# A change to a kernel

A Trainium2 kernel in raw Bass. Each change is traced through the code before it is run; then its result is given, and at the end why.

## The inputs

From the reference program:

~~~python
kernel_name = 'mk_decoder_postln_d1_seqx_r8_0bb897'
~~~

The reference program's inputs, by name, type and shape:

~~~text
x: float32 [8, 256, 128]
ctx_1024: float32 [8, 1601, 128]
L0_attn_Wq: float32 [128, 128]
L0_attn_Wk: float32 [128, 128]
L0_attn_Wv: float32 [128, 128]
L0_attn_Wp: float32 [128, 128]
L0_attn_pos_emb_k: float32 [256, 8]
L0_xattn_Wq: float32 [128, 128]
L0_xattn_Wk: float32 [128, 128]
L0_xattn_Wv: float32 [128, 128]
L0_xattn_Wo: float32 [128, 128]
L0_ffn_Wr: float32 [128, 8]
L0_ffn_W1: float32 [8, 128, 512]
L0_ffn_W2: float32 [8, 512, 128]
~~~

## The kernel

This version passes the check below. Parts that the changes do not touch are left out, as marked.

~~~python
import concourse.bass as bass
from concourse import mybir
from contextlib import ExitStack
def decoder_layer(nc, x, ctx_in, w_self, pos_emb, w_cross, w_router, w1, w2, out):
    f32, bf16, i32 = mybir.dt.float32, mybir.dt.bfloat16, mybir.dt.int32
    ALU = mybir.AluOpType
    ACT = mybir.ActivationFunctionType
    AX = mybir.AxisListType.X
    P = 128
    B, S, D = x.shape
    TK = ctx_in.shape[1]
    HD = pos_emb.shape[1]
    H = D // HD
    R = pos_emb.shape[0] // 2
    E, _, FF = w1.shape
    ST = S // P
    TT = -(-TK // P)
# ... lines 18 to 23 left out
    G = 4
    HG = H // G
    NP = 3
    KR = NP * NP * HD
    KM = KR + NP
    V1 = HD + 1
    LAG = 6
    SLOTS = -(-TT // 2)
    BLK = SLOTS * H
# ... lines 33 to 40 left out
    def use(s, k, name, arg=0):
        uses.append((s, k, name, arg))
    for s in range(16):
        for k in range(SLOTS):
            if s == 0 and k in (1, 3, 5):
                use(s, k, ("xT", "qk", "v")[k // 2])
            if s == 1 and 1 <= k <= 4:
                use(s, k, "ctxT", k - 1)
            if 5 <= s <= 12 and k == 0:
                use(s, k, "pv", s - 5)
            if 2 <= s <= 5:
                for n in ((0, 1) if k == 0 else (k + 1,)):
                    use(s, k, "qe", (s - 2) * 8 + n)
            if 4 <= s <= 11:
                if k in (1, 2):
                    use(s, k, "sc", 2 * (s - 4) + k - 1)
                if k in (4, 5):
# ... lines 58 to 69 stand in the diff
    slot_uses = {}
    for s, k, n, a in uses:
        slot_uses.setdefault((s, k), []).append((n, a))
    ctx = ExitStack()
    with ctx:
        def sb(name, shape, dt=f32):
            return ctx.enter_context(nc.sbuf_tensor(name, shape, dt))
        def sem(name):
            return ctx.enter_context(nc.semaphore(name))
        d_sq = nc.dram_tensor("d_sq", (B, NP, NP, HD, H, S), bf16).ap()
        d_sk = nc.dram_tensor("d_sk", (B, NP, HD, H, S), bf16).ap()
        d_q = nc.dram_tensor("d_q", (B, NP, NP, HD, H, S), bf16).ap()
        d_k = nc.dram_tensor("d_k", (B, NP, HD, H, TP), bf16).ap()
        d_m = nc.dram_tensor("d_m", (B, NP, H, ST, P), bf16).ap()
        d_e = nc.dram_tensor("d_e", (NP, HD, 4 * P), bf16).ap()
        d_rel = nc.dram_tensor("d_rel", (G, ST, P, HG * RW), f32).ap()
        d_disp = nc.dram_tensor("d_disp", (E * CAP, D), f32).ap()
        d_eout = nc.dram_tensor("d_eout", (E * CAP, D), f32).ap()
        ident = sb("ident", [P, P])
        ones_bf = sb("ones_bf", [P, P], bf16)
        upper = sb("upper", [P, P], bf16)
# ... lines 91 to 95 left out
        wraw = bias_raw[:, 0:8 * D].rearrange("p (w d) -> p w d", w=8)
        zeros = bias_raw[:, 8 * D:13 * D]
        etab = bias_raw[0:HD, 13 * D:17 * D]
        etmp = bias_raw[0:HD, 17 * D:21 * D]
        epart = bias_raw[0:HD, 21 * D:27 * D].bitcast(bf16).rearrange("p (c r) -> p c r", c=NP)
        wT = sb("wT", [P, 8, D])
        WQ, WK, WV, WP, XQ, XK, XV, XO = range(8)
        wr = sb("wr", [P, E])
        posr = sb("posr", [P, 2, HD])
        estack = sb("estack", [KR, 4 * P], bf16)
# ... lines 106 to 112 stand in the diff
        qe = sb("qe", [P, ST, HG * RW])
        zp = sb("zp", [P, 2, ST, S])
# ... lines 115 to 137 stand in the diff
        qs = sb("qs", [KM, H, S], bf16)
        vb = sb("vb", [P, G, TT, HG, V1])
        mx4 = sb("mx4", [P, H, ST, NCH])
        nmx = sb("nmx", [P, H, ST])
        m32 = sb("m32", [HG * ST, P])
# ... lines 143 to 150 stand in the diff
        mv2 = sb("mv2", [P, ST, 2])
        rs2 = sb("rs2", [P, ST])
        x2 = sb("x2", [P, ST, D])
# ... lines 154 to 194 left out
        banks = [ctx.enter_context(nc.psum_tensor(f"bank{i}", [P, 512], f32)) for i in range(8)]
        b_sc = banks[0:2]
        b_mx = banks[2:4]
        b_o = banks[4]
        b_side = banks[5:7]
        b_fin = banks[7]
# ... lines 201 to 215 left out
        s_sqd = sem("self_parts_stored")
        s_sst = sem("self_stacks_loaded")
        s_rel = [[sem(f"relative_scores_stored_{a}{c}") for c in range(ST)] for a in range(2)]
        s_bias = [[sem(f"bias_loaded_{a}{c}") for c in range(ST)] for a in range(2)]
# ... lines 220 to 225 stand in the diff
        s_mv1, s_rs1 = sem("moments1_ready"), sem("deviation1_ready")
        s_mv2, s_rs2 = sem("moments2_ready"), sem("deviation2_ready")
        s_mv3, s_rs3 = sem("moments3_ready"), sem("deviation3_ready")
        s_rch = [sem(f"deviation_step_{i}") for i in range(3)]
        s_qp = sem("q_parts_steps")
        s_qd = sem("q_parts_stored")
        s_kp = sem("k_parts_steps")
        s_kd = sem("k_parts_stored")
# ... lines 234 to 243 left out
        s_md = sem("maxima_parts_stored")
        s_ml = [sem(f"maxima_rows_loaded_{g}") for g in range(G)]
# ... lines 246 to 252 stand in the diff
        s_x2 = sem("x2_ready")
        s_le = sem("router_exp_ready")
# ... lines 255 to 276 left out
        def wait(eng, s, v):
            if isinstance(v, int):
                if v > 0:
                    eng.wait_ge(s, v)
            elif eng.engine in (mybir.EngineType.SP, mybir.EngineType.Pool):
                wait_alone(eng, s, v)
            else:
                eng.wait_ge(s, v)
        class Steps:
            def __init__(self, eng, s, per, alone=False):
                self.eng, self.s, self.per, self.k, self.alone = eng, s, per, 0, alone
            def link(self, b, ins):
                self.k = self.k % self.per + 1
                ins.then_inc(self.s, 1)
                if self.alone and not isinstance(b, int):
                    wait_alone(self.eng, self.s, b * self.per + self.k)
                else:
                    wait(self.eng, self.s, b * self.per + self.k)
# ... lines 295 to 300 left out
        def wait_read(eng, b, name, arg=0):
            wait(eng, *use_read(b, index[(name, arg)]))
        def wait_full(eng, b, name, arg=0):
# ... lines 304 to 306 left out
        def wait_free(eng, b, name, arg=0):
# ... lines 308 to 313 left out
        def run(eng, maxima, attend, finish, side, maxt):
            def period(b, prev=True, cur=True, nxt=True):
                for s in range(H):
                    for k in range(SLOTS):
                        if k == 0 and s == 0 and prev:
                            maxt(b - 1, G - 1)
                        if k == 0 and s in (HG, 2 * HG, 3 * HG) and cur:
                            maxt(b, s // HG - 1)
                        if cur:
                            maxima(b, s, k)
                        if s < LAG and prev:
                            attend(b - 1, H - LAG + s, k)
                        if s >= LAG and cur:
                            attend(b, s - LAG, k)
                        if prev:
                            finish(b - 1, s, k)
                        if nxt:
                            side(b + 1, s, k)
            for s in range(H):
                for k in range(SLOTS):
                    side(0, s, k)
            period(0, prev=False)
            with eng.Fori(1, B - 1) as b:
                period(b)
            period(B - 1, nxt=False)
            period(B, cur=False, nxt=False)
        def nothing(*_):
# ... lines 341 to 347 stand in the diff
            for i, w in enumerate([*w_self, *w_cross]):
                sp.dma_start(wraw[:, i, :], w).then_inc(s_win, 16)
            sp.dma_start(wr[:], w_router).then_inc(s_win, 16)
            sp.dma_start(posr[:], pos_emb.rearrange("(r p) d -> p r d", p=P)).then_inc(s_win, 16)
            wait(sp, s_ep, NPC)
            sp.dma_start(d_e.rearrange("a d r -> d a r"), epart[:]).then_inc(s_ed, 16)
            wait(sp, s_ed, 16)
            for c in range(NP):
                sp.dma_start(estack[c * NP * HD:(c + 1) * NP * HD, :],
# ... lines 357 to 361 left out
            def stacks(b, g, q=True, kv=True):
                wait(sp, s_pv, (b - 1) * BLK + (g + 1) * HG * SLOTS)
                if kv:
                    wait(sp, s_kd, 16 * NP * (b + 1))
# ... lines 366 to 374 left out
                if q:
                    wait(sp, s_qd, 16 * NP * NP * (b + 1))
# ... lines 377 to 379 left out
            def side(b, s, k):
# ... lines 381 to 390 left out
                if (s, k) == (1, 0):
                    wait(sp, s_sqd, 16 * (NP * NP + NP) * (b + 1))
# ... lines 393 to 397 left out
                    for c in range(NP):
                        sp.dma_start(sk[c * NP * HD:(c + 1) * NP * HD].rearrange("r h s -> r (h s)"),
                                     d_sk[bass.ds(b, 1)].rearrange("o a d h s -> (o a d) (h s)")
                                     ).then_inc(s_sst, 16)
                for g in range(G):
# ... lines 403 to 408 left out
                    if (s, k) == ((3, 1), (4, 1), (6, 1), (8, 1))[g]:
                        wait(sp, s_z, ST * (H * b + HG * (g - 1)))
                        for st in range(ST):
                            wait(sp, s_rel[g % 2][st], 16 * (2 * b + g // 2 + 1))
                            sp.dma_start(bias[:, g % 2, st],
# ... lines 414 to 419 stand in the diff
                    if s == 13:
                        stacks(b, 1, q=False)
# ... lines 422 to 427 stand in the diff
                if (s, k) == (5, SLOTS - 1):
                    stacks(b, 3)
                if k == 4 and s in (HG, 2 * HG, 3 * HG):
                    rows(b, s // HG - 1)
# ... lines 432 to 443 stand in the diff
                    e = e2 * 2 + i
                    wait(sp, s_eow, e)
                    sp.dma_start(w1s[:, i, :], w1[bass.ds(e, 1)].rearrange("o d f -> (o d) f")
                                 ).then_inc(s_ew[i], 16)
                    sp.dma_start(w2s[:, i], w2[bass.ds(e, 1)].rearrange("o (t p) d -> p (o t) d", p=P)
                                 ).then_inc(s_ew[i], 16)
                    wait(sp, s_sct, 16 * NTOK)
                    for r in range(NR):
                        n = min(P, CAP - r * P)
                        sp.dma_start(ein[0:n, i, r, :], d_disp[bass.ds(e * CAP + r * P, n), :]
                                     ).then_inc(s_ew[i], 16)
                    wait(sp, s_eo, 2 * (e + 1))
                    for r in range(NR):
                        n = min(P, CAP - r * P)
                        sp.dma_start(d_eout[bass.ds(e * CAP + r * P, n), :], eo[0:n, i, r, :]
# ... lines 459 to 468 left out
        def _(pool):
            nc.gpsimd.memset(ident[:], 0.0).then_inc(s_const, 1)
# ... lines 471 to 484 left out
            def deviation(n, mv, rs, step, done):
                nc.gpsimd.tensor_scalar(rs, mv, EPS, None, ALU.add).then_inc(step, 1)
                wait(pool, step, n + 1)
                nc.gpsimd.tensor_tensor(rs, rs, minus_half[:, 0:rs.shape[1]], ALU.pow).then_inc(done, 1)
            def split(b, src, tmp, part, steps):
                steps.link(b, nc.gpsimd.tensor_copy(part(0), src))
                steps.link(b, nc.gpsimd.tensor_tensor(tmp, src, part(0), ALU.subtract))
                steps.link(b, nc.gpsimd.tensor_copy(part(1), tmp))
                steps.link(b, nc.gpsimd.tensor_tensor(part(2), tmp, part(1), ALU.subtract))
            esteps = Steps(pool, s_ep, NPC)
            wait(pool, s_etab, 6)
            split(0, etab[:], etmp[:], lambda a: epart[:, a, :], esteps)
            self_steps, q_steps = Steps(pool, s_sqp, NPC), Steps(pool, s_qp, NPC)
            k_steps, m_steps = Steps(pool, s_kp, NPC), Steps(pool, s_mp, NPC)
# ... lines 499 to 505 stand in the diff
                            pool.dma_start(d_sq[bass.ds(b, 1), c, a].rearrange("o d h s -> h (o d) s"),
                                           qkp[:, c, 0:S]).then_inc(s_sqd, 16)
                        pool.dma_start(d_sk[bass.ds(b, 1), c].rearrange("o d h s -> h (o d) s"),
                                       qkp[:, c, S:2 * S]).then_inc(s_sqd, 16)
# ... lines 510 to 527 stand in the diff
                                           qp[:, c, :]).then_inc(s_qd, 16)
                    wait(pool, s_x1, 1 * (b + 1))
                    nc.gpsimd.tensor_copy(xall[:, bass.ds(b * ST, ST), :], x1[:]).then_inc(s_x1c, 1)
            def maxt(b, g):
                wait(pool, s_m32, G * b + g + 1)
                wait(pool, s_md, 16 * (G * b + g))
                split(G * b + g, m32[:], mt[:], lambda a: mp[:, a, :], m_steps)
# ... lines 535 to 541 stand in the diff
                    wait(pool, s_disp, b + 1)
                    wait(pool, s_zero, 16 * (E * CAP // (5 * P)))
                    for st in range(ST):
                        nc.gpsimd.indirect_dma_start(
                            out=d_disp, out_offset=bass.IndirectOffsetOnAxis(ap=slot_i[:, st:st + 1], axis=0),
                            in_=x2[:, st, :], in_offset=None, bounds_check=E * CAP - 1,
                            oob_is_err=False).then_inc(s_sct, 16)
                    nc.gpsimd.tensor_copy(xall[:, bass.ds(b * ST, ST), :], x2[:])
                    nc.gpsimd.tensor_copy(slots[:, bass.ds(b * ST, ST)], slot_i[:])
                    nc.gpsimd.tensor_copy(fac[:, bass.ds(b * ST, ST)], fac1[:]).then_inc(s_x2c, 1)
                    wait(pool, s_sct, 16 * ST * (b + 1))
            run(pool, nothing, nothing, finish, side, maxt)
            wait(pool, s_x2c, B)
            wait(pool, s_pv, B * BLK)
# ... lines 556 to 569 left out
        def _(act):
            for w in range(2):
                act.wait_ge(s_wt, w + 1)
                nc.scalar.copy(wT[:, 4 * w:4 * w + 4, :].rearrange("p w d -> p (w d)"),
                               banks[w][:, :]).then_inc(s_wtc, 1)
            def keep(b, name, arg, dst, n):
                bank, read = wait_full(act, b, name, arg)
                nc.scalar.copy(dst, bank[:, 0:n]).then_inc(read, 1)
            def side(b, s, k):
                for name, arg in slot_uses.get((s, k), ()):
# ... lines 580 to 585 stand in the diff
                        if arg < 3:
                            nc.scalar.copy(ctxT[:, arg * 4 * P:(arg + 1) * 4 * P], bank[:, :]).then_inc(read, 1)
                        else:
                            nc.scalar.copy(ctxT[:, (TT - 1) * P:TK], bank[:, OVER:P]).then_inc(read, 1)
                    if name == "kp":
                        keep(b, name, arg, k32[:, C0[arg]:C0[arg + 1]], C0[arg + 1] - C0[arg])
                    if name == "qe":
                        g, st, n = arg // 8, arg % 8 // HG, arg % HG
# ... lines 594 to 605 stand in the diff
                    for st in range(ST):
                        nc.scalar.activation(zp[:, h % 2, st, :], zp[:, h % 2, st, :], ACT.Exp,
                                             bias=snb[:, h, st:st + 1], scale=SCALE).then_inc(s_sp, 1)
            def attend(b, h, k):
                n = b * BLK + h * SLOTS + k
                w = S * min(2, TT - 2 * k)
                act.wait_ge(s_l2, n + 1)
                wait(act, s_pv, n - 1)
# ... lines 614 to 632 stand in the diff
                for i in range(2):
                    e = e2 * 2 + i
                    act.wait_ge(s_et, e + 1)
                    nc.scalar.copy(einT[:, i, :], banks[0][:, 0:CAP]).then_inc(s_etc, 1)
# ... lines 637 to 643 left out
        def _(dve):
            dch, fch = Steps(dve, s_dch, NDC, alone=True), Steps(dve, s_fch, NFC, alone=True)
# ... lines 646 to 650 left out
            nc.vector.memset(vst[:, :, :, :, HD], 1.0).then_inc(s_etab, 1)
            dve.wait_ge(s_etab, 1)
            nc.vector.tensor_scalar(vst[:, :, TT - 1, :, HD],
                                    vst[:, :, TT - 1, :, HD],
                                    vmask[:, 0:1], None, ALU.mult).then_inc(s_etab, 1)
            dve.wait_ge(s_wt, 3)
            pT_neg, pT_pos = banks[2][0:HD, P:2 * P], banks[2][0:HD, 0:P]
            nc.vector.tensor_scalar(etab[:, P:2 * P], pT_neg, 2.0, None, ALU.mult).then_inc(s_etab, 1)
            nc.vector.tensor_scalar(etab[:, 2 * P:3 * P], pT_pos, 2.0, None, ALU.mult).then_inc(s_etab, 1)
            dve.wait_ge(s_etab, 4)
            nc.vector.tensor_copy(etab[:, 0:P], etab[:, P:P + 1].to_broadcast([HD, P])).then_inc(s_etab, 1)
            nc.vector.tensor_copy(etab[:, 3 * P:4 * P],
                                  etab[:, 3 * P - 1:3 * P].to_broadcast([HD, P])).then_inc(s_etab, 1)
            def moments(b, steps, y, stats, mv, done, tiles):
                for t in tiles:
                    last = nc.vector.bn_stats(stats[:, t, :], y[:, t, :])
                steps.link(b, last)
                for t in tiles:
                    last = nc.vector.bn_aggr(mv[:, t, :], stats[:, t, :])
                last.then_inc(done, 1)
            def normalize(y, mv, rs, dst, tiles):
                for t in tiles:
                    last = nc.vector.tensor_scalar(dst[:, t, :], y[:, t, :], mv[:, t, 0:1], rs[:, t:t + 1],
# ... lines 674 to 679 stand in the diff
                        nc.vector.tensor_copy(sv[:, :, :, 0:HD],
                                              bank[:, 0:ST * D].rearrange("p (t h d) -> p t h d", t=ST, h=H)
                                              ).then_inc(read, 1)
                    if name == "vp":
                        wait(dve, s_vl[G - 1], 16 * b)
                        bank, read = wait_full(dve, b, name, arg)
                        for t in range(4 * arg, min(4 * arg + 4, TT)):
                            src = bank[:, (t % 4) * D:(t % 4 + 1) * D].rearrange("p (g h d) -> p g h d", g=G, h=HG)
                            if t < TT - 1:
                                last = nc.vector.tensor_copy(vst[:, :, t, :, 0:HD], src)
                            else:
                                last = nc.vector.tensor_scalar(vst[:, :, t, :, 0:HD], src, vmask[:, 0:1], None,
                                                               ALU.mult)
                        last.then_inc(read, 1)
                    if name == "sc":
                        h, g = arg, arg // HG
                        bank, _ = wait_full(dve, b, name, arg)
# ... lines 697 to 699 left out
                        for st in range(ST):
                            if h % HG == 0:
                                wait_alone(dve, s_bias[g % 2][st], 16 * (2 * b + g // 2 + 1))
                            nc.vector.tensor_tensor_reduce(
                                out=zp[:, h % 2, st, :], in0=bank[:, st * S:(st + 1) * S],
# ... lines 705 to 707 left out
                        nc.vector.tensor_scalar(snb[:, h, :], smx[:, h, :], -SCALE, None, ALU.mult).then_inc(s_nb, 1)
                    if name == "pt":
                        bank, read = wait_full(dve, b, name, arg)
                        if arg >= 2:
                            wait_full(dve, b, "pv", arg // 2 - 1)
# ... lines 713 to 733 stand in the diff
            def maxima(b, h, k):
                for i in ((k,) if k < SLOTS - 1 else (k, k + 1)):
# ... lines 736 to 739 left out
                if k == SLOTS - 1 and h % HG == HG - 1:
                    g = h // HG
                    dve.wait_ge(s_l1r, NL1 * b + 8 * h + 8)
# ... lines 743 to 772 stand in the diff
                    fch.link(b, nc.vector.tensor_tensor(oh[:], pe_[:], pmx[:].unsqueeze(2).to_broadcast([P, ST, E]),
                                                        ALU.is_equal))
                    fch.link(b, nc.vector.tensor_tensor(oh[:], oh[:],
                                                        rank[:].unsqueeze(1).to_broadcast([P, ST, E]), ALU.mult))
                    nc.vector.reciprocal(psm[:], psm[:])
                    fch.link(b, nc.vector.tensor_reduce(okk[:], oh[:], AX, ALU.max))
                    nc.vector.tensor_tensor(fac1[:], pmx[:], psm[:], ALU.mult)
# ... lines 780 to 789 stand in the diff
                    nc.vector.tensor_scalar(base[:], okk[:], -float(CAP), float(E * CAP - 1), ALU.mult, ALU.add)
                    fch.link(b, nc.vector.tensor_tensor(acc[:, 0], acc[:, 0], ohb[:, 1, :], ALU.add))
                    nc.vector.tensor_tensor(base[:], base[:], pos[:], ALU.add)
                    fch.link(b, nc.vector.tensor_scalar(koff[:], kept[:], -OOB, OOB, ALU.mult, ALU.add))
                    nc.vector.tensor_scalar(fac1[:], fac1[:], -1.0, None, ALU.add)
                    fch.link(b, nc.vector.tensor_tensor(slot_i[:], base[:], koff[:], ALU.add))
                    fch.link(b, nc.vector.tensor_tensor(fac1[:], fac1[:], kept[:], ALU.mult))
                    nc.vector.tensor_scalar(fac1[:], fac1[:], 1.0, None, ALU.add).then_inc(s_disp, 1)
            run(dve, maxima, nothing, finish, side, nothing)
# ... lines 799 to 829 left out
        def _(pe):
# ... lines 831 to 841 left out
            def mm(dst, lhsT, rhs, start=True, stop=True, shared=False):
                return nc.tensor.matmul(dst, lhsT, rhs, start=start, stop=stop, skip_group_check=shared)
            def product(b, name, arg):
# ... lines 845 to 850 left out
                if name == "kp" and arg == 0:
                    for n in (2, 3):
                        wait_read(pe, b, "ctxT", n)
                if name == "qe" and arg == 0:
                    pe.wait_ge(s_sst, 16 * (1 + NP) * (b + 1))
                    pe.wait_ge(s_est, 16 * NP)
                if name == "pt":
                    pe.wait_ge(s_sp, ST * (H * b + arg + 1))
                if name == "pv":
                    for n in (0, 1):
# ... lines 861 to 871 stand in the diff
                    wait_read(pe, b, "x1T")
                bank, full = wait_free(pe, b, name, arg)
                if name == "xT":
                    for st in range(ST):
                        last = nc.tensor.transpose(bank[:, st * P:(st + 1) * P], xin[:, st, :], ident[:])
                if name == "qk":
                    for i, w in enumerate((WQ, WK)):
                        last = mm(bank[:, i * S:(i + 1) * S], wT[:, w, :], xT[:])
                if name == "v":
                    for st in range(ST):
                        last = mm(bank[:, st * D:(st + 1) * D], xT[:, st * P:(st + 1) * P], wT[:, WV, :])
                if name == "ctxT":
                    for t in range(4 * arg, min(4 * arg + 4, TT)):
                        last = nc.tensor.transpose(bank[:, (t % 4) * P:(t % 4 + 1) * P], ctxs[:, t, :], ident[:])
                if name == "kp":
                    last = mm(bank[:, 0:C0[arg + 1] - C0[arg]], wT[:, XK, :], ctxT[:, C0[arg]:C0[arg + 1]])
                if name == "vp":
                    for t in range(4 * arg, min(4 * arg + 4, TT)):
                        t0 = t * P if t < TT - 1 else LAST0
                        last = mm(bank[:, (t % 4) * D:(t % 4 + 1) * D], ctxT[:, t0:t0 + P], wT[:, XV, :])
                if name == "qe":
                    g, st, n = arg // 8, arg % 8 // HG, arg % HG
                    e0 = (ST - 1 - st) * P
                    last = mm(bank[:, 0:RW], sq[:, g * HG + n, st * P:(st + 1) * P], estack[:, e0:e0 + RW])
                if name == "sc":
                    for st in range(ST):
                        last = mm(bank[:, st * S:(st + 1) * S], sq[:, arg, st * P:(st + 1) * P], sk[:, arg, :])
                if name == "pt":
                    for st in range(ST):
                        for jt in range(ST):
                            last = nc.tensor.transpose(bank[:, jt * S + st * P:jt * S + (st + 1) * P],
# ... lines 903 to 918 stand in the diff
                if name == "cq":
                    last = mm(bank[:, 0:S], wT[:, XQ, :], x1T[:])
                last.then_inc(full, 1)
            def side(b, s, k):
                for name, arg in slot_uses.get((s, k), ()):
                    product(b, name, arg)
            def maxima(b, h, k):
                if k == 0 and h % HG == 0:
                    g = h // HG
                    pe.wait_ge(s_kl[g], 16 * NP * (b + 1))
                    pe.wait_ge(s_ql[g], 16 * (b + 1))
                for i in ((k,) if k < SLOTS - 1 else (k, k + 1)):
                    st, c = i // NCH, i % NCH
                    wait(pe, s_l1r, NL1 * b + 8 * h + i - 1)
                    mm(b_mx[i % 2][:, 0:C0[c + 1] - C0[c]], qs[0:KR, h, st * P:(st + 1) * P],
                       ks[0:KR, h, C0[c]:C0[c + 1]]).then_inc(s_l1, 1)
            def maxt(b, g):
# ... lines 936 to 942 stand in the diff
            def scores(b, h, k):
                n = b * BLK + h * SLOTS + k
                i, g = h * SLOTS + k, h // HG
# ... lines 946 to 948 left out
                for t in range(2 * k, min(2 * k + 2, TT)):
                    t0 = t * P if t < TT - 1 else LAST0
                    last = mm(b_sc[i % 2][:, (t % 2) * S:(t % 2 + 1) * S], ks[:, h, t0:t0 + P], qs[:, h, :])
                last.then_inc(s_l2, 1)
            def attend(b, h, k):
                n = b * BLK + h * SLOTS + k
                i, g = h * SLOTS + k, h // HG
                if isinstance(b, int) and (b, h, k) == (0, 0, 0):
                    scores(b, h, k)
                if k < SLOTS - 1:
                    scores(b, h, k + 1)
                elif h < H - 1:
# ... lines 961 to 976 stand in the diff
                    if j:
# ... lines 978 to 1009 stand in the diff
                    mm(b_fin[:, E:2 * E], ones_bf[:], ohb[:, 0, :], start=False, stop=False)
                    mm(b_fin[:, E:2 * E], ones_bf[:], acc[:, 0], start=False).then_inc(s_fw, 1)
            def last_maxt(b, n):
                if isinstance(b, int) and b == B - 1:
                    return G * B
                return G * (b + 1) + n
            run(pe, maxima, attend, finish, side, maxt)
            def experts(e2):
                for i in range(2):
# ... lines 1019 to 1021 left out
                    for r in range(NR):
                        n = min(P, CAP - r * P)
                        last = nc.tensor.transpose(banks[0][:, r * P:r * P + n], ein[0:n, i, r, :], ident[0:n, 0:n])
# ... lines 1025 to 1028 left out
                    for f in range(FT):
                        mm(banks[1 + f][:, 0:CAP], w1s[:, i, f * P:(f + 1) * P], einT[:, i, :]).then_inc(s_eh, 1)
# ... lines 1031 to 1062 left out
~~~

## The check

Each version is built for the chip and then run in the instruction-level simulator with its race detector on. The run must end, and the outputs must be finite and agree with the reference within bounds. A version can fail by a data race, a semaphore race, a deadlock, NaN or inf, wrong values, a read of memory that it has not written, or a refusal by the build. The simulator fills memory that was never written with NaN and refuses most reads of bytes that still belong to an earlier tile. The race detector takes semaphore waits and drains, with what follows from them, as order. Queue order serves between TensorE's matmuls and transposes, except in the row-tile case below; on another engine it does not order a compute instruction's write after an earlier compute instruction's read, whatever the distance. It also counts as data races, when nothing orders them, two engines on one PSUM bank and 32-partition quadrant, reads included; two matmuls from different row tiles of one tiling mode into one bank and quadrant; and two Pool instructions in which different Q7 cores both read or both write the same 16 partitions, the cores being counted from each operand's start partition. A wait on an engine's compute instruction covers its earlier compute instructions. Most reads of SBUF or PSUM bytes last written under another tensor's name are refused, padding included.

## Change 1, to the kernel above

~~~diff
--- before.py
+++ after.py
@@ -58,12 +58,10 @@
                     use(s, k, "pt", 2 * (s - 4) + k - 4)
             if 6 <= s <= 9 and k in (3, 6):
                 use(s, k, ("kp", "vp")[(s - 6) // 2], 2 * ((s - 6) % 2) + (k == 6))
-            if s == 12 and k in (1, 2):
-                use(s, k, "oT", k - 1)
-            if s == 12 and k == 4:
+            if s == 12 and k == 6:
                 use(s, k, "wp")
-            if s == 13 and k in (1, 3):
-                use(s, k, ("x1T", "cq")[k // 2])
+            if s == 13 and k in (2, 4):
+                use(s, k, ("x1T", "cq")[k // 2 - 1])
     NU = len(uses)
     assert NU % 2 == 0
     index = {(n, a): u for u, (_, _, n, a) in enumerate(uses)}
@@ -106,7 +104,6 @@
         xin = sb("xin", [P, ST, D])
         xT = sb("xT", [P, S])
         qk32 = sb("qk32", [P, 2 * S])
-        qkp = sb("qkp", [P, NP, 2 * S], bf16)
         sq = sb("sq", [KR, H, S], bf16)
         sk = sb("sk", [KR, H, S], bf16)
         sv = sb("sv", [P, ST, H, V1])
@@ -115,23 +112,23 @@
         smx = sb("smx", [P, H, ST])
         snb = sb("snb", [P, H, ST])
         pT = sb("pT", [P, 2, 2 * S])
-        soraw = sb("soraw", [P, H, ST, V1])
-        srec = sb("srec", [P, H, ST])
-        so = sb("so", [P, ST, H, HD])
-        soT = sb("soT", [P, ST, P])
+        soraw = sb("soraw", [V1, 2, 2, S])
+        sonum = sb("sonum", [P, S])
+        soden = sb("soden", [P, S])
+        soT = sb("soT", [P, S])
         y1 = sb("y1", [P, ST, D])
         st1 = sb("st1", [P, ST, 6])
         mv1 = sb("mv1", [P, ST, 2])
         rs1 = sb("rs1", [P, ST])
         x1 = sb("x1", [P, ST, D])
         x1T = sb("x1T", [P, S])
-        q32 = sb("q32", [P, S])
-        qp = sb("qp", [P, NP, S], bf16)
+        q32 = qk32[:, 0:S]
         ctxs = sb("ctxs", [P, TT, D])
         ctxT = sb("ctxT", [P, TK])
         k32 = sb("k32", [P, TP])
         tmp32 = sb("tmp32", [P, TP])
         kp = sb("kp", [P, NP, TP], bf16)
+        qkp, qp = kp[:, :, 0:2 * S], kp[:, :, 0:S]
         vst = sb("vst", [P, G, TT, HG, V1])
         ks_raw = sb("ks_raw", [P, H * TP], bf16)
         ks = ks_raw[0:KM, :].rearrange("p (h t) -> p h t", h=H)
@@ -143,8 +140,9 @@
         mt = sb("mt", [HG * ST, P])
         mp = sb("mp", [HG * ST, NP, P], bf16)
         pr = sb("pr", [P, 2, 2 * S])
-        orec = sb("orec", [P, ST, H])
-        o = sb("o", [P, ST, H, HD])
+        oraw = sb("oraw", [V1, 2, 2, S])
+        onum = sb("onum", [P, S])
+        oden = sb("oden", [P, S])
         oT = sb("oT", [P, S])
         y2 = sb("y2", [P, ST, D])
         st2 = sb("st2", [P, ST, 6])
@@ -220,6 +218,7 @@
         s_z = sem("self_scores_maxed")
         s_nb = sem("self_bias_ready")
         s_sp = sem("self_probs_ready")
+        s_sod = [sem("self_outputs_spread_even"), sem("self_outputs_spread_odd")]
         s_so = sem("self_outputs_ready")
         s_x1 = sem("x1_ready")
         s_dch = sem("side_vector_steps")
@@ -246,7 +245,9 @@
         s_l2 = sem("scores_written")
         s_pr = sem("probs_ready")
         s_pv = sem("probs_used")
-        s_or = sem("outputs_read")
+        s_oc = sem("head_outputs_kept")
+        s_od = [sem("outputs_spread_even"), sem("outputs_spread_odd")]
+        s_or = sem("outputs_ready")
         s_fw = sem("finish_bank_written")
         s_fr = sem("finish_bank_read")
         s_fch = sem("finish_vector_steps")
@@ -341,7 +342,7 @@
             pass
         NDC, NFC = 2, 12
         NPC = 4
-        NF = 5
+        NF = 4
         block = ctx.enter_context(nc.Block())
         @block.sync
         def _(sp):
@@ -414,6 +415,12 @@
                                          bass.AP(tensor=d_rel.tensor, offset=(g * ST + st) * P * HG * RW + P,
                                                  ap=[[HG * RW - 1, P], [RW, HG], [1, S]])
                                          ).then_inc(s_bias[g % 2][st], 16)
+                if k == 2 and 5 <= s < 5 + H // 2:
+                    p = s - 5
+                    if p == 0:
+                        wait(sp, s_so, b)
+                    wait_read(sp, b, "pv", p)
+                    spread(soraw, sonum, soden, p, s_sod[p % 2])
                 if k == SLOTS - 1:
                     if s == 11:
                         stacks(b, 0, q=False)
@@ -422,6 +429,20 @@
                     if s == 15:
                         stacks(b, 0, kv=False)
                         stacks(b, 1, kv=False)
+            def spread(raw, num, den, p, done):
+                rows = slice(2 * HD * p, 2 * HD * (p + 1))
+                sp.dma_start(num[rows, :].rearrange("(h d) s -> d h s", h=2), raw[0:HD, p % 2]).then_inc(done, 16)
+                sp.dma_start(den[rows, :].rearrange("(h d) s -> h d s", h=2),
+                             raw[HD:V1, p % 2].unsqueeze(2).to_broadcast([1, 2, HD, S])
+                             ).then_inc(done, 16)
+            def attend(b, h, k):
+                if k == 4 and h % 2 == 0 and h:
+                    spread_pair(b, h // 2 - 1)
+            def spread_pair(b, p):
+                if p == 0:
+                    wait(sp, s_or, b)
+                wait(sp, s_oc, H * b + 2 * p + 2)
+                spread(oraw, onum, oden, p, s_od[p % 2])
             def maxima(b, s, k):
                 if (s, k) == (1, SLOTS - 1):
                     stacks(b, 2)
@@ -432,12 +453,14 @@
             def finish(b, s, k):
                 if (s, k) == (0, 4):
                     rows(b, G - 1)
+                if (s, k) == (6, 2):
+                    spread_pair(b, H // 2 - 1)
             def rows(b, g):
                 wait(sp, s_md, 16 * (G * b + g + 1))
                 sp.dma_start(qs[KR:KM, g * HG:(g + 1) * HG, :].rearrange("r h s -> r (h s)"),
                              d_m[bass.ds(b, 1), :, g * HG:(g + 1) * HG]
                              .rearrange("o c h t s -> (o c) (h t s)")).then_inc(s_ml[g], 16)
-            run(sp, maxima, nothing, finish, side, nothing)
+            run(sp, maxima, attend, finish, side, nothing)
             wait(sp, s_pv, B * BLK)
             def experts(e2):
                 for i in range(2):
@@ -499,7 +522,7 @@
             def side(b, s, k):
                 if (s, k) == (0, 5):
                     wait_read(pool, b, "qk")
-                    wait(pool, s_sqd, 16 * (NP * NP + NP) * b)
+                    wait(pool, s_qd, 16 * NP * NP * b)
                     split(b, qk32[:], tmp32[:, 0:2 * S], lambda a: qkp[:, a, :], self_steps)
                     for c in range(NP):
                         for a in range(NP):
@@ -510,18 +533,18 @@
                 if (s, k) == (8, 1):
                     for n in (2, 3):
                         wait_read(pool, b, "kp", n)
-                    wait(pool, s_kd, 16 * NP * b)
+                    wait(pool, s_sqd, 16 * (NP * NP + NP) * (b + 1))
                     split(b, k32[:], tmp32[:], lambda a: kp[:, a, :], k_steps)
                     for c in range(NP):
                         pool.dma_start(d_k[bass.ds(b, 1), c].rearrange("o d h t -> h (o d) t"),
                                        kp[:, c, :]).then_inc(s_kd, 16)
-                if (s, k) == (12, 5):
+                if (s, k) == (13, 0):
                     wait(pool, s_mv1, b + 1)
                     deviation(b, mv1[:, :, 1], rs1[:], s_rch[0], s_rs1)
-                if (s, k) == (13, 3):
+                if (s, k) == (13, 5):
                     wait_read(pool, b, "cq")
-                    wait(pool, s_qd, 16 * NP * NP * b)
-                    split(b, q32[:], tmp32[:, 0:S], lambda a: qp[:, a, :], q_steps)
+                    wait(pool, s_kd, 16 * NP * (b + 1))
+                    split(b, q32, tmp32[:, 0:S], lambda a: qp[:, a, :], q_steps)
                     for c in range(NP):
                         for a in range(NP):
                             pool.dma_start(d_q[bass.ds(b, 1), c, a].rearrange("o d h s -> h (o d) s"),
@@ -535,7 +558,7 @@
                 pool.dma_start(d_m[bass.ds(b, 1), :, g * HG:(g + 1) * HG].rearrange("o c h t s -> (h t) (o c) s"),
                                mp[:]).then_inc(s_md, 16)
             def finish(b, s, k):
-                if (s, k) == (6, 6):
+                if (s, k) == (7, 6):
                     wait(pool, s_mv2, b + 1)
                     deviation(b, mv2[:, :, 1], rs2[:], s_rch[1], s_rs2)
                 if (s, k) == (10, 4):
@@ -580,6 +603,7 @@
                     if name == "xT":
                         keep(b, name, arg, xT[:], S)
                     if name == "qk":
+                        wait(act, s_qp, NPC * b)
                         keep(b, name, arg, qk32[:], 2 * S)
                     if name == "ctxT":
                         bank, read = wait_full(act, b, name, arg)
@@ -594,12 +618,10 @@
                         if n == 0:
                             wait(act, s_rel[(g - 1) % 2][st], 16 * (2 * b + (g - 1) // 2 + 1))
                         keep(b, name, arg, qe[:, st, n * RW:(n + 1) * RW], RW)
-                    if name == "oT":
-                        keep(b, name, arg, soT[:, arg, :], P)
                     if name == "x1T":
                         keep(b, name, arg, x1T[:], S)
                     if name == "cq":
-                        keep(b, name, arg, q32[:], S)
+                        keep(b, name, arg, q32, S)
                 if 4 <= s <= 11 and k in (3, 4):
                     h = 2 * (s - 4) + k - 3
                     act.wait_ge(s_nb, H * b + h + 1)
@@ -614,19 +636,26 @@
                 i = h * SLOTS + k
                 nc.scalar.activation(pr[:, i % 2, 0:w], b_sc[i % 2][:, 0:w], ACT.Exp,
                                      scale=SCALE).then_inc(s_pr, 1)
+                if k == 2 and h:
+                    keep_head(b, h - 1)
+            def keep_head(b, h):
+                act.wait_ge(s_pv, b * BLK + (h + 1) * SLOTS)
+                if h % 2 == 0:
+                    wait(act, s_od[h // 2 % 2], 32 * (H // 4 * b + h // 4))
+                nc.scalar.copy(oraw[:, h // 2 % 2, h % 2, :],
+                               b_o[0:V1, h % 2 * S:(h % 2 + 1) * S]).then_inc(s_oc, 1)
             def maxt(b, g):
                 act.wait_ge(s_mT, G * b + g + 1)
                 wait(act, s_mp, NPC * (G * b + g))
                 nc.scalar.copy(m32[:], b_fin[0:HG * ST, 0:P]).then_inc(s_m32, 1)
             def finish(b, s, k):
-                if (s, k) == (6, 3):
-                    act.wait_ge(s_fw, NF * b + 1)
-                    nc.scalar.copy(oT[:], b_fin[:, 0:S]).then_inc(s_fr, 1)
-                if (s, k) == (8, 2):
-                    act.wait_ge(s_fw, NF * b + 3)
+                if (s, k) == (6, 0):
+                    keep_head(b, H - 1)
+                if (s, k) == (8, 4):
+                    act.wait_ge(s_fw, NF * b + 2)
                     nc.scalar.copy(x2T[:], b_fin[:, 0:S]).then_inc(s_fr, 1)
-                if (s, k) == (8, 6):
-                    act.wait_ge(s_fr, NF * b + 4)
+                if (s, k) == (9, 1):
+                    act.wait_ge(s_fr, NF * b + 3)
                     nc.scalar.activation(pe_[:], pe_[:], ACT.Exp).then_inc(s_le, 1)
             run(act, nothing, attend, finish, side, maxt)
             def experts(e2):
@@ -674,6 +703,11 @@
                                                    ALU.subtract, ALU.mult)
                 return last
             def side(b, s, k):
+                if (s, k) == (12, 5):
+                    for i in range(2):
+                        dve.wait_ge(s_sod[i], 32 * H // 4 * (b + 1))
+                    dch.link(b, nc.vector.reciprocal(soden[:], soden[:]))
+                    nc.vector.tensor_tensor(soT[:], sonum[:], soden[:], ALU.mult).then_inc(s_so, 1)
                 for name, arg in slot_uses.get((s, k), ()):
                     if name == "v":
                         bank, read = wait_full(dve, b, name, arg)
@@ -713,21 +747,16 @@
                         nc.vector.tensor_copy(pT[:, arg % 2, :], bank[:, :]).then_inc(read, 1)
                     if name == "pv":
                         bank, read = wait_full(dve, b, name, arg)
-                        nc.vector.tensor_copy(soraw[:, 2 * arg:2 * arg + 2].rearrange("p h t e -> p (h t e)"),
-                                              bank[:, 0:2 * ST * V1]).then_inc(read, 1)
-                        if arg == H // 2 - 1:
-                            wait_read(dve, b, "pv", arg)
-                            dch.link(b, nc.vector.reciprocal(srec[:], soraw[:, :, :, HD]))
-                            nc.vector.tensor_tensor(so[:].rearrange("p t h d -> p h t d"), soraw[:, :, :, 0:HD],
-                                                    srec[:].unsqueeze(3).to_broadcast([P, H, ST, HD]),
-                                                    ALU.mult).then_inc(s_so, 1)
+                        wait(dve, s_sod[arg % 2], 32 * (H // 4 * b + arg // 2))
+                        nc.vector.tensor_copy(soraw[:, arg % 2].rearrange("p h s -> p (h s)"),
+                                              bank[0:V1, :]).then_inc(read, 1)
                     if name == "wp":
                         bank, read = wait_full(dve, b, name, arg)
                         nc.vector.tensor_tensor(y1[:].rearrange("p t d -> p (t d)"), bank[:, 0:ST * D],
                                                 xin[:].rearrange("p t d -> p (t d)"), ALU.add).then_inc(read, 1)
                         wait_read(dve, b, "wp")
                         moments(b, dch, y1, st1, mv1, s_mv1, range(ST))
-                if (s, k) == (12, 6):
+                if (s, k) == (13, 1):
                     dve.wait_ge(s_rs1, b + 1)
                     wait(dve, s_x1c, b)
                     normalize(y1, mv1, rs1, x1, range(ST)).then_inc(s_x1, 1)
@@ -743,30 +772,28 @@
                     nc.vector.tensor_reduce(nmx[:, g * HG:(g + 1) * HG, :], mx4[:, g * HG:(g + 1) * HG], AX,
                                             ALU.max, negate=True).then_inc(s_nm, 1)
             def finish(b, s, k):
-                if (s, k) == (6, 0):
-                    dve.wait_ge(s_pv, BLK * (b + 1))
-                    raw = b_o[:, 0:ST * H * V1].rearrange("p (t h e) -> p t h e", t=ST, h=H)
-                    fch.link(b, nc.vector.reciprocal(orec[:], raw[:, :, :, HD]))
-                    nc.vector.tensor_tensor(o[:], raw[:, :, :, 0:HD],
-                                            orec[:].unsqueeze(3).to_broadcast([P, ST, H, HD]),
-                                            ALU.mult).then_inc(s_or, 1)
-                if (s, k) == (6, 6):
-                    dve.wait_ge(s_fw, NF * b + 2)
+                if (s, k) == (7, 1):
+                    for i in range(2):
+                        dve.wait_ge(s_od[i], 32 * H // 4 * (b + 1))
+                    fch.link(b, nc.vector.reciprocal(oden[:], oden[:]))
+                    nc.vector.tensor_tensor(oT[:], onum[:], oden[:], ALU.mult).then_inc(s_or, 1)
+                if (s, k) == (7, 5):
+                    dve.wait_ge(s_fw, NF * b + 1)
                     dve.wait_ge(s_x1c, b + 1)
                     nc.vector.tensor_tensor(y2[:], b_fin[:, 0:ST * D].rearrange("p (t d) -> p t d", t=ST),
                                             xall[:, bass.ds(b * ST, ST), :], ALU.add).then_inc(s_fr, 1)
-                    dve.wait_ge(s_fr, NF * b + 2)
+                    dve.wait_ge(s_fr, NF * b + 1)
                     moments(b, fch, y2, st2, mv2, s_mv2, range(ST))
-                if (s, k) == (7, 1):
+                if (s, k) == (8, 1):
                     dve.wait_ge(s_rs2, b + 1)
                     normalize(y2, mv2, rs2, x2, range(ST)).then_inc(s_x2, 1)
-                if (s, k) == (8, 5):
-                    dve.wait_ge(s_fw, NF * b + 4)
+                if (s, k) == (9, 0):
+                    dve.wait_ge(s_fw, NF * b + 3)
                     logits = b_fin[:, 0:ST * E].rearrange("p (t e) -> p t e", t=ST)
                     fch.link(b, nc.vector.tensor_reduce(lmx[:], logits, AX, ALU.max))
                     nc.vector.tensor_tensor(pe_[:], logits, lmx[:].unsqueeze(2).to_broadcast([P, ST, E]),
                                             ALU.subtract).then_inc(s_fr, 1)
-                if (s, k) == (9, 1):
+                if (s, k) == (9, 3):
                     dve.wait_ge(s_le, b + 1)
                     nc.vector.tensor_reduce(pmx[:], pe_[:], AX, ALU.max)
                     fch.link(b, nc.vector.tensor_reduce(psm[:], pe_[:], AX, ALU.add))
@@ -780,10 +807,10 @@
                     nc.vector.tensor_tensor(ohb[:], oh[:], okk[:].unsqueeze(2).to_broadcast([P, ST, E]),
                                             ALU.is_equal).then_inc(s_oh, 1)
                 if (s, k) == (10, 2):
-                    dve.wait_ge(s_fw, NF * b + 5)
+                    dve.wait_ge(s_fw, NF * b + 4)
                     nc.vector.tensor_tensor(cum[:], b_fin[:, 0:ST * E].rearrange("p (t e) -> p t e", t=ST), ohb[:],
                                             ALU.mult).then_inc(s_fr, 1)
-                    dve.wait_ge(s_fr, NF * b + 5)
+                    dve.wait_ge(s_fr, NF * b + 4)
                     nc.vector.tensor_reduce(pos[:], cum[:], AX, ALU.add)
                     fch.link(b, nc.vector.tensor_tensor(acc[:, 0], acc[:, 0], ohb[:, 0, :], ALU.add))
                     nc.vector.tensor_scalar(kept[:], pos[:], float(CAP), None, ALU.is_le)
@@ -861,11 +888,8 @@
                         wait_read(pe, b, "pt", 2 * arg + n)
                     if arg == 0:
                         wait_read(pe, b, "v")
-                if name == "oT":
+                if name == "wp":
                     pe.wait_ge(s_so, b + 1)
-                if name == "wp":
-                    for n in (0, 1):
-                        wait_read(pe, b, "oT", n)
                 if name == "x1T":
                     pe.wait_ge(s_x1, b + 1)
                 if name == "cq":
@@ -903,16 +927,12 @@
                                                        zp[:, arg % 2, st, jt * P:(jt + 1) * P], ident[:])
                 if name == "pv":
                     for n in range(2):
-                        for st in range(ST):
-                            for jt in range(ST):
-                                c = (n * ST + st) * V1
-                                last = mm(bank[:, c:c + V1], pT[:, n, jt * S + st * P:jt * S + (st + 1) * P],
-                                          sv[:, jt, 2 * arg + n, :], start=jt == 0, stop=jt == ST - 1)
-                if name == "oT":
-                    last = nc.tensor.transpose(bank[:, 0:P], so[:, arg].rearrange("p h d -> p (h d)"), ident[:])
+                        for jt in range(ST):
+                            last = mm(bank[0:V1, n * S:(n + 1) * S], sv[:, jt, 2 * arg + n, :],
+                                      pT[:, n, jt * S:(jt + 1) * S], start=jt == 0, stop=jt == ST - 1)
                 if name == "wp":
                     for st in range(ST):
-                        last = mm(bank[:, st * D:(st + 1) * D], soT[:, st, :], wT[:, WP, :])
+                        last = mm(bank[:, st * D:(st + 1) * D], soT[:, st * P:(st + 1) * P], wT[:, WP, :])
                 if name == "x1T":
                     for st in range(ST):
                         last = nc.tensor.transpose(bank[:, st * P:(st + 1) * P], x1[:, st, :], ident[:])
@@ -936,7 +956,7 @@
                 pe.wait_ge(s_nm, G * b + g + 1)
                 wait(pe, s_m32, G * b + g)
                 if g in (1, 2):
-                    wait(pe, s_fr, NF * (b - 1) + (2 if g == 1 else NF))
+                    wait(pe, s_fr, NF * (b - 1) + (1 if g == 1 else NF))
                 nc.tensor.transpose(b_fin[0:HG * ST, 0:P],
                                     nmx[:, g * HG:(g + 1) * HG, :].rearrange("p h t -> p (h t)"),
                                     ident[:]).then_inc(s_mT, 1)
@@ -961,16 +981,14 @@
                     scores(b, h + 1, 0)
                 elif not (isinstance(b, int) and b == B - 1):
                     scores(b + 1, 0, 0)
-                if k == 0 and h == 0:
-                    wait(pe, s_or, b)
+                if k == 0:
+                    wait(pe, s_oc, H * b + h - 1)
                 if k == 0 and h % HG == 0:
                     pe.wait_ge(s_vl[g], 16 * (b + 1))
                 pe.wait_ge(s_pr, n + 1)
                 for t in range(2 * k, min(2 * k + 2, TT)):
-                    for st in range(ST):
-                        c = (st * H + h) * V1
-                        last = mm(b_o[:, c:c + V1], pr[:, i % 2, (t % 2) * S + st * P:(t % 2) * S + (st + 1) * P],
-                                  vb[:, g, t, h % HG, :], start=t == 0 and st == 0, stop=t == TT - 1, shared=True)
+                    last = mm(b_o[0:V1, h % 2 * S:(h % 2 + 1) * S], vb[:, g, t, h % HG, :],
+                              pr[:, i % 2, (t % 2) * S:(t % 2 + 1) * S], start=t == 0, stop=t == TT - 1, shared=True)
                 last.then_inc(s_pv, 1)
             def finish(b, s, k):
                 def bank_free(j, maxima_done):
@@ -978,32 +996,26 @@
                         wait(pe, s_fr, NF * b + j)
                     if maxima_done is not None:
                         wait(pe, s_m32, maxima_done)
-                if (s, k) == (6, 2):
+                if (s, k) == (7, 3):
                     pe.wait_ge(s_or, b + 1)
                     bank_free(0, last_maxt(b, 1))
                     for st in range(ST):
-                        last = nc.tensor.transpose(b_fin[:, st * P:(st + 1) * P],
-                                                   o[:, st].rearrange("p h d -> p (h d)"), ident[:])
-                    last.then_inc(s_fw, 1)
-                if (s, k) == (6, 5):
-                    bank_free(1, None)
-                    for st in range(ST):
                         last = mm(b_fin[:, st * D:(st + 1) * D], oT[:, st * P:(st + 1) * P], wT[:, XO, :])
                     last.then_inc(s_fw, 1)
-                if (s, k) == (8, 1):
+                if (s, k) == (8, 3):
                     pe.wait_ge(s_x2, b + 1)
-                    bank_free(2, last_maxt(b, 2))
+                    bank_free(1, last_maxt(b, 2))
                     for st in range(ST):
                         last = nc.tensor.transpose(b_fin[:, st * P:(st + 1) * P], x2[:, st, :], ident[:])
                     last.then_inc(s_fw, 1)
-                if (s, k) == (8, 4):
-                    bank_free(3, None)
+                if (s, k) == (8, 6):
+                    bank_free(2, None)
                     for st in range(ST):
                         last = mm(b_fin[:, st * E:(st + 1) * E], x2T[:, st * P:(st + 1) * P], wr[:])
                     last.then_inc(s_fw, 1)
                 if (s, k) == (10, 1):
                     pe.wait_ge(s_oh, b + 1)
-                    bank_free(4, None)
+                    bank_free(3, None)
                     mm(b_fin[:, 0:E], upper[:], ohb[:, 0, :], stop=False)
                     mm(b_fin[:, 0:E], ones_bf[:], acc[:, 0], start=False)
                     mm(b_fin[:, E:2 * E], upper[:], ohb[:, 1, :], stop=False)
~~~

### Trace

1. Hunks in order.
   - Slot table: `oT` goes, and `wp`, `x1T`, `cq` move to (12,6), (13,2), (13,4).
   - Buffers: `qkp` and `qp` become views of `kp`, and `q32` a view of `qk32`. `soraw` becomes [V1,2,2,S], and `oraw` of the same shape, `sonum`, `soden`, `onum`, `oden` and a flat `soT` are new.
   - Semaphores: `s_sod`, `s_oc`, `s_od` are new. `NF` goes from 5 to 4.
   - SP: `spread`, `spread_pair` and `attend` are new.
   - Pool: waits on the shared `kp` bytes are rearranged and slots move.
   - ACT: the `s_qp` wait and `keep_head` are new, and the `oT` copies go.
   - DVE: division now runs after the spread, and `s_fr`/`s_fw` are renumbered.
   - PE: `pv` and the attend products are turned round, with output [V1, S]. The `b_o` wait moves from `s_or` to `s_oc`, and the finish transposes of `o` go.

2. Sizes. `banks` hold 512 fp32 and `qk` fills 2*S, so S=256 and ST=2. `H // 2` pairs with `pv` args 0..7 give H=16, with HD=8, V1=9 and D=128. Slots k reach 6, so SLOTS=7 and BLK=112. LAG=6.

3. Does the shared `kp` memory hold?
   - The `qkp` split waits for `s_qd` at 16*9*b, all earlier `qp` stores.
   - The `kp` split waits for `s_sqd` at 16*12*(b+1), this block's `qkp` stores.
   - The `qp` split waits for `s_kd` at 48*(b+1).
   - Each reuse follows the full count of the DMAs that read the bytes, so the three views take turns safely.
   - For `qk32`, ACT's `qk` copy waits for `s_qp` at 4b, so the earlier `q32` split is over. The `cq` copy follows x1, hence Pool's deviation at (13,0), hence the split at (0,5).

4. Is the self `pv` product sound? `sv[:, jt, 2 * arg + n, :]` is [128,9], and `pT[:, n, jt*S:(jt+1)*S]` holds rows j and columns s. Contraction over j gives [9,256] in `bank[0:V1, n*S:...]`. Group n=0 closes before n=1 starts, so the second start flag clears bits that nothing still needs. DVE copies 512 columns into `soraw[:, arg % 2]`. Shapes agree.

5. Pacing of `soraw`: arg=2 waits for `s_sod[0]` at 32, the two DMAs of pair 0. arg=3 waits for `s_sod[1]` at 32. At b=1, arg=0 waits for 32*4=128, all four even pairs. The final wait `32 * H // 4 * (b + 1)` is 128 on each. The counts agree.

6. Now the DMA patterns. `num[rows, :].rearrange("(h d) s -> d h s", h=2)` is an SBUF destination whose second dim h steps 8 partitions, and `den[...]` as h, d, s steps one partition in its second dim. The Trainium skill's DMA page says an SBUF-side pattern whose non-leading dim steps whole partitions builds, runs and mis-addresses, staying inside the partition of dim 0. On silicon, rows 8 to 15 of each pair in `sonum` would then go unwritten and the second head's data would land 8*256*4 = 8192 bytes further in the same partition. Whether the simulator addresses it so, or by flat index, is not shown. This is a serious suspicion, but its form in the check is open.

7. Next, `b_o`. It is one bank, and head h uses columns `h % 2 * S` on, partitions 0:9. Thus both halves lie in the same bank and the same quadrant 0. PE writes with `mm(b_o[0:V1, ...]).then_inc(s_pv)`. ACT reads in `keep_head` with `nc.scalar.copy(oraw[...], b_o[0:V1, ...]).then_inc(s_oc, 1)`. Are these kept apart?

8. Trip b=0, h=1.
   - ACT at (1,2), n=9: waits for `s_l2` at 10 and `s_pv` at 8, does the exp and raises `s_pr` to 10. It then enters `keep_head(0,0)`, which waits for `s_pv` at 7, already met, and reads columns 0:256.
   - `s_pv` at 8 means products up to n=7, that is (1,0), are done.
   - PE at (1,1), n=8: waits for `s_pr` at 9, which came from ACT's earlier exp. It writes columns 256:512.
   - PE at (1,2), n=9: waits for `s_pr` at 10, raised before the copy.
   - PE's only wait on `s_oc` is at k=0: `wait(pe, s_oc, H * b + h - 1)`, here 0.

   So nothing puts the PE products of n=8 and n=9 before or after ACT's copy.

9. Does a later wait close it? PE at (1,3) waits for `s_pr` at 11, an ACT instruction after the copy, so it and later products follow the copy. That leaves n=8 and n=9 unordered. ACT's side has no wait reaching `s_pv` 9 or 10 before the copy. PE's score products feed `s_l2`, but for n=8 only products earlier on the PE queue matter: score n+1 is issued before pv n. `s_l2` at 10 is the score for n=9, issued in attend(1,1) before that slot's pv, so pv n=8 is not covered either.

10. A middle trip, b=1, h=8: the base is 112+56=168. At k=2 ACT waits for `s_pv` at 169, so only k=0 is ordered before the copy. `s_oc` for PE at k=0 is 16+7=23, heads 0 to 6 of that block, so head 7's copy again overlaps k=1 and k=2. The last head is copied by `keep_head(b, H - 1)` at finish (6,0); in `period(1)` ACT first runs attend(1,0,0), and PE's attend(1,0,0) waits for `s_oc` only at 15, fourteen heads being indices 0 to 14. That product also meets the copy of head 15.

11. The rule: the PSUM page of the Trainium skill says two engines on one bank and quadrant at once collide even at disjoint columns, with no arbitration. The check counts that pair as a data race. Splitting the halves by column protects the bytes, not the bank. This follows on every schedule, since order is judged by waits.

12. Remaining places, briefly.
   - `oraw`: head 4 waits for `s_od[0]` at 32, pair 0's DMAs, and `spread_pair` waits for `s_oc` at 2p+2. Consistent.
   - `onum` reuse waits for `s_or` at b.
   - In finish, `b_fin` has four fills and four reads counted on `s_fr`. DVE raises `s_fr` to 1, ACT to 2, DVE to 3 and 4, matching `bank_free(0..3)` and maxt's 1 or NF.
   - ACT's head 1 copy precedes SP's pair 0 spread at (2,4), and head 4's copy at (5,2) follows, so no cycle shows.

13. Ranking. The unordered PE products and ACT copies in `b_o` are certain from the printed lines. The partition-stepping spread DMAs come earlier in time, and if addressed as on the chip they would leave `sonum` rows unwritten or strike other tensors, but how the simulator treats them is not established. The forecast is that this version fails with a data race, the PSUM bank conflict between `keep_head` and the next head's products.

Verdict before the run: it fails with a data race (chance of passing: 7 in 100).

### Result

The version was refused by the build.

~~~text
AssertionError: Cannot rearrange SBTensorHandle or PSumTensorHandle across different partitions
  line 463, in _: run(sp, maxima, attend, finish, side, nothing)
  line 335, in run: side(0, s, k)
  line 423, in side: spread(soraw, sonum, soden, p, s_sod[p % 2])
  line 434, in spread: sp.dma_start(num[rows, :].rearrange("(h d) s -> d h s", h=2), raw[0:HD, p % 2]).then_inc(done, 16)
~~~

## Trying a fix

Step 6 names the pattern: line 434 splits partitions as `"(h d) s -> d h s"`, refused outright; `den` does likewise. Per-head row slices avoid both, giving four DMAs, count 64. The race of steps 7 to 11 is cured too: keep the head at k=0, with PE waiting.

~~~diff
--- before.py
+++ after.py
@@ -431,9 +431,10 @@
                         stacks(b, 1, kv=False)
             def spread(raw, num, den, p, done):
-                rows = slice(2 * HD * p, 2 * HD * (p + 1))
-                sp.dma_start(num[rows, :].rearrange("(h d) s -> d h s", h=2), raw[0:HD, p % 2]).then_inc(done, 16)
-                sp.dma_start(den[rows, :].rearrange("(h d) s -> h d s", h=2),
-                             raw[HD:V1, p % 2].unsqueeze(2).to_broadcast([1, 2, HD, S])
-                             ).then_inc(done, 16)
+                for h in range(2):
+                    rows = slice(HD * (2 * p + h), HD * (2 * p + h + 1))
+                    sp.dma_start(num[rows, :], raw[0:HD, p % 2, h]).then_inc(done, 16)
+                    sp.dma_start(den[rows, :],
+                                 raw[HD:V1, p % 2, h].unsqueeze(1).to_broadcast([1, HD, S])
+                                 ).then_inc(done, 16)
             def attend(b, h, k):
                 if k == 4 and h % 2 == 0 and h:
@@ -637,10 +638,10 @@
                 nc.scalar.activation(pr[:, i % 2, 0:w], b_sc[i % 2][:, 0:w], ACT.Exp,
                                      scale=SCALE).then_inc(s_pr, 1)
-                if k == 2 and h:
+                if k == 0 and h:
                     keep_head(b, h - 1)
             def keep_head(b, h):
                 act.wait_ge(s_pv, b * BLK + (h + 1) * SLOTS)
                 if h % 2 == 0:
-                    wait(act, s_od[h // 2 % 2], 32 * (H // 4 * b + h // 4))
+                    wait(act, s_od[h // 2 % 2], 64 * (H // 4 * b + h // 4))
                 nc.scalar.copy(oraw[:, h // 2 % 2, h % 2, :],
                                b_o[0:V1, h % 2 * S:(h % 2 + 1) * S]).then_inc(s_oc, 1)
@@ -706,5 +707,5 @@
                 if (s, k) == (12, 5):
                     for i in range(2):
-                        dve.wait_ge(s_sod[i], 32 * H // 4 * (b + 1))
+                        dve.wait_ge(s_sod[i], 64 * H // 4 * (b + 1))
                     dch.link(b, nc.vector.reciprocal(soden[:], soden[:]))
                     nc.vector.tensor_tensor(soT[:], sonum[:], soden[:], ALU.mult).then_inc(s_so, 1)
@@ -748,5 +749,5 @@
                     if name == "pv":
                         bank, read = wait_full(dve, b, name, arg)
-                        wait(dve, s_sod[arg % 2], 32 * (H // 4 * b + arg // 2))
+                        wait(dve, s_sod[arg % 2], 64 * (H // 4 * b + arg // 2))
                         nc.vector.tensor_copy(soraw[:, arg % 2].rearrange("p h s -> p (h s)"),
                                               bank[0:V1, :]).then_inc(read, 1)
@@ -775,5 +776,5 @@
                 if (s, k) == (7, 1):
                     for i in range(2):
-                        dve.wait_ge(s_od[i], 32 * H // 4 * (b + 1))
+                        dve.wait_ge(s_od[i], 64 * H // 4 * (b + 1))
                     fch.link(b, nc.vector.reciprocal(oden[:], oden[:]))
                     nc.vector.tensor_tensor(oT[:], onum[:], oden[:], ALU.mult).then_inc(s_or, 1)
@@ -983,5 +984,5 @@
                     scores(b + 1, 0, 0)
                 if k == 0:
-                    wait(pe, s_oc, H * b + h - 1)
+                    wait(pe, s_oc, H * b + h)
                 if k == 0 and h % HG == 0:
                     pe.wait_ge(s_vl[g], 16 * (b + 1))
~~~

No partition axis is rearranged, and all four spread waits count 64 per pair. In `b_o`, ACT copies head h-1 after its last product, and PE starts head h after that copy; the needed score is issued earlier, so no cycle arises. The main risk is the `den` DMA, whose source [1, HD, S] and target [HD, S] differ in shape, though existing stores such as `d_k` do too. Another hidden fault remains possible. Chance of passing: 62 in 100.

The patched version passed the check.

The run confirms that the build accepts the row slices and the differing shapes of the `den` DMA, and that the whole version passes; the patched version was not run on a chip. The patch cures the refusal. "`den` does likewise" is true of the pattern, but no run reached that call. The race hunks were not tested alone. They give up the overlap of ACT's copy with the next head's products in `b_o`.

## Why change 1 failed

The builder lets no SBUF or PSUM handle be rearranged across partitions; that rule comes from the message. The Trainium skill's DMA page says that an SBUF view stepping whole partitions in a later dim builds and runs but mis-addresses, whereas this builder stops it earlier. Before the change no DMA regrouped these outputs: DVE divided them and PE transposed them.

On a chip. The build refuses this version, so no program exists and nothing reaches a chip.

The trace in hindsight. Step 6 took over the page's statement that such a view builds. It then weighed only how the chip and the simulator would address it. It never asked whether the builder accepts the call, and step 13 ranked it behind the bank conflict. The printed kernel gave a hint: `d_sq` and `d_sk` are regrouped by `"o d h s -> h (o d) s"` on the DRAM side, and SBUF views such as `qs[KR:KM, ...]` keep their first dim.

The conflict of steps 7 to 11 is a second fault by the PSUM rule, but no run showed it. The patched version does not have it: `keep_head(b, h - 1)` now runs at k=0, and PE waits for `s_oc` at `H * b + h` before the first product of head h, so copy and products take turns in the bank.

Step 10 has a miscount: indices 0 to 14 are fifteen heads, not fourteen. Its conclusion stands.

To carry over. When a change rearranges an SBUF or PSUM view, check first whether the pattern regroups the partition dim; the builder here refuses a rearrange across partitions before any race can matter. For a DMA, issue one per block of partitions with plain row slices, or do the regrouping on the DRAM side.
